# A change to a kernel

A Trainium2 kernel in raw Bass. Each change is traced through the code before it is run; then its result is given, and at the end why.

## The inputs

From the reference program:

~~~python
kernel_name = 'mk_conv_seq_d1_conv_nhwc96_23ea7d'
_drawn_inputs = setup_inputs
def setup_inputs(seed: int = 0):
    np.random.seed(seed)
    _w = jnp.asarray
    def _rec_inputs():
        import jax
        import jax.numpy as jnp
        _gk = jax.random.key(seed)
        x = -0.0002221 + 1 * jax.random.normal(jax.random.fold_in(_gk, 1), (4, 256, 256, 96), jnp.float32)
        return x
    x = _rec_inputs()
    def _L0_conv_setup():
        import jax, jax.numpy as jnp
        import numpy as np
        EMBED = 96
        HEADS = 3
        KD = EMBED // HEADS
        WIN = 8
        SHIFT = 4
        EPS = 1e-06
        def _ln(x, g, b):
            m = jnp.mean(x, axis=-1, keepdims=True)
            v = jnp.mean(jnp.square(x - m), axis=-1, keepdims=True)
            return (x - m) * jax.lax.rsqrt(v + EPS) * g + b
        key = jax.random.key(seed)
        ks = jax.random.split(key, 8)
        d = EMBED
        s = 0.02
        def rn(k, shape):
            return jax.random.normal(k, shape, jnp.float32) * s
        return {'x': jax.random.normal(ks[0], (4, 256, 256, d), jnp.float32), 'ln1_g': jnp.ones((d,), jnp.float32), 'ln1_b': jnp.zeros((d,), jnp.float32), 'wq': rn(ks[1], (d, HEADS, KD)), 'bq': jnp.zeros((HEADS, KD), jnp.float32), 'wk': rn(ks[2], (d, HEADS, KD)), 'bk': jnp.zeros((HEADS, KD), jnp.float32), 'wv': rn(ks[3], (d, HEADS, KD)), 'bv': jnp.zeros((HEADS, KD), jnp.float32), 'wo': rn(ks[4], (HEADS, KD, d)), 'bo': jnp.zeros((d,), jnp.float32), 'ln2_g': jnp.ones((d,), jnp.float32), 'ln2_b': jnp.zeros((d,), jnp.float32), 'w1': rn(ks[5], (d, 4 * d)), 'b1': jnp.zeros((4 * d,), jnp.float32), 'w2': rn(ks[6], (4 * d, d)), 'b2': jnp.zeros((d,), jnp.float32)}
    _L0_conv_all = _L0_conv_setup()
    _L0_conv_in = {k: v for k, v in _L0_conv_all.items() if k in ('ln1_g', 'ln1_b', 'wq', 'bq', 'wk', 'bk', 'wv', 'bv', 'wo', 'bo', 'ln2_g', 'ln2_b', 'w1', 'b1', 'w2', 'b2', )}
    del _L0_conv_all
    return {
        "x": x,
        "L0_conv_ln1_g": _L0_conv_in["ln1_g"],
        "L0_conv_ln1_b": _L0_conv_in["ln1_b"],
        "L0_conv_wq": _L0_conv_in["wq"],
        "L0_conv_bq": _L0_conv_in["bq"],
        "L0_conv_wk": _L0_conv_in["wk"],
        "L0_conv_bk": _L0_conv_in["bk"],
        "L0_conv_wv": _L0_conv_in["wv"],
        "L0_conv_bv": _L0_conv_in["bv"],
        "L0_conv_wo": _L0_conv_in["wo"],
        "L0_conv_bo": _L0_conv_in["bo"],
        "L0_conv_ln2_g": _L0_conv_in["ln2_g"],
        "L0_conv_ln2_b": _L0_conv_in["ln2_b"],
        "L0_conv_w1": _L0_conv_in["w1"],
        "L0_conv_b1": _L0_conv_in["b1"],
        "L0_conv_w2": _L0_conv_in["w2"],
        "L0_conv_b2": _L0_conv_in["b2"],
    }
def setup_inputs(seed=0):
    import zlib
    import numpy as np
    out = dict(_drawn_inputs(seed))
    spreads = {'L0_conv_ln1_g': (1.0, 0.6),
     'L0_conv_ln1_b': (0.0, 0.8),
     'L0_conv_bq': (0.0, 0.8),
     'L0_conv_bk': (0.0, 0.8),
     'L0_conv_bv': (0.0, 0.372),
     'L0_conv_bo': (0.0, 0.1),
     'L0_conv_ln2_g': (1.0, 0.6),
     'L0_conv_ln2_b': (0.0, 0.8),
     'L0_conv_b1': (0.0, 0.423),
     'L0_conv_b2': (0.0, 0.1)}
    factors = {'L0_conv_wq': 8.0, 'L0_conv_wk': 8.0, 'L0_conv_wv': 8.0}
    for name, (base, spread) in spreads.items():
        noise = np.random.default_rng([zlib.crc32(name.encode()), seed]).standard_normal(out[name].shape)
        drawn = base * np.exp(spread * noise) if base else spread * noise
        out[name] = jnp.asarray(drawn.astype(out[name].dtype))
    for name, factor in factors.items():
        out[name] = (out[name] * factor).astype(out[name].dtype)
    return out
~~~

## The kernel

This version passes the check below. Parts that the changes do not touch are left out, as marked.

~~~python
from contextlib import ExitStack
import concourse.bass as bass
from concourse import mybir
FP32 = mybir.dt.float32
FP32R = mybir.dt.float32r
ALU = mybir.AluOpType
ACT = mybir.ActivationFunctionType
AXIS = mybir.AxisListType
IMAGES, HEIGHT, WIDTH, C = 4, 256, 256, 96
HEADS, KD, WIN, SHIFT = 3, 32, 8, 4
F = 4 * C
FCHUNKS = F // 128
EPS = 1e-6
SCALE = KD ** -0.5
P = 128
WROWS = IMAGES * HEIGHT // WIN
UNITS = 2 * WROWS
WINDOWS = WIDTH // WIN // 2
WT = WIN * WIN
TOK = WINDOWS * WT
TILES = TOK // P
QUADS = WINDOWS // 4
BATCH = 16
BATCH_ROWS = BATCH // 2
BATCHES = UNITS // BATCH
SLOTS = 2 * BATCH
ROW = WIDTH * C
SEG = WIN * C
ONES = C
LOAD_DMAS = (2, 6)
SHARES = TOK // 2
GROUP = 4 * C
SPLIT_STEPS = ((0, 0), (1, 0), (0, 1))
PART = QUADS
def swin_block(nc, x, ln1_g, ln1_b, wq, bq, wk, bk, wv, bv, wo, bo, ln2_g, ln2_b, w1, b1, w2, b2, out):
    x_rows = x.rearrange("b (g r) w c -> (b g) r (w c)", r=SHIFT)
    out_rows = out.rearrange("b (g r) w c -> (b g) r (w c)", r=SHIFT)
    with ExitStack() as ctx:
        def sb(name, *shape, dtype=FP32):
            return ctx.enter_context(nc.sbuf_tensor(name, list(shape), dtype))
        def sb_split(name, *shape):
            return [sb(f"{name}_{half}", *shape, dtype=FP32R) for half in ("upper", "lower")]
        def sem(name):
            return ctx.enter_context(nc.semaphore(name))
        stream = sb("stream", P, SLOTS, SEG)
        normed1 = sb("normed1", P, TILES, C)
        normed2 = sb("normed2", P, TILES, C)
        hT = sb("hT", P, TOK)
        hT_split = sb_split("hT", P, TOK)
# ... lines 50 to 52 left out
        probs = sb("probs", P, 2, HEADS, 2 * PART, WT)
        probsT = sb("probsT", P, HEADS, QUADS, P)
        oT = sb("oT", P, TOK)
        h2T = sb_split("h2T", P, TOK)
        gelu = sb("gelu", P, FCHUNKS, TOK)
        qkv_raw = sb("qkv_raw", C, 3, C)
        qkv_w = sb("qkv_w", P, 3, C)
        qk_split = sb_split("qk_split", P, 2, C)
        wo_w = sb("wo_w", P, C)
        w1_raw = sb("w1_raw", C, F)
        w1_w = sb("w1_w", P, F)
        w1_split = sb_split("w1_split", P, F)
        w2_w = sb("w2_w", P, FCHUNKS, C)
        b2_all = sb("b2_all", P, C)
        ln_cols = sb("ln_cols", C, 4)
        bias_rows = sb("bias_rows", P, 3 * C + F)
        ident = sb("ident", P, P)
        eps_col = sb("eps_col", P, 1)
        stats = [sb(f"stats{i}", P, TILES, 6) for i in (1, 2)]
# ... lines 72 to 87 left out
        psum = ctx.enter_context(nc.psum_tensor("psum", [P, 8, 512], FP32))
        S_BANKS = ((0, 1, 2), (5, 6, 7))
        PT_BANKS = (3, 4, 0)
        T_BANKS = (3, 4)
        QK_BANKS = (3, 4, 2, 5)
        PV_BANKS = (0, 1)
        V_BANKS = (3, 4)
        O_BANKS = (6, 7)
        T2_BANKS = (0, 1)
        UP_BANKS = ((0, 2, 1), (3, 4, 5))
        DOWN_BANKS = (6, 7)
        weights_in = sem("weights_in")
        consts_set = sem("consts_set")
        passed = sem("passed")
        ident_zeroed = sem("ident_zeroed")
        rows_cleared = sem("rows_cleared")
        bias_folded = sem("bias_folded")
        weights_ready = sem("weights_ready")
# ... lines 106 to 109 left out
        max_step = sem("max_step")
        copy_step = sem("copy_step")
        centre_step = sem("centre_step")
        upper_step = sem("upper_step")
        split_step = sem("split_step")
        log1_step = sem("log1_step")
        log2_step = sem("log2_step")
# ... lines 117 to 137 left out
        rstd2_ready = sem("rstd2_ready")
        ln2_ready = sem("ln2_ready")
        b2_added = sem("b2_added")
        t2_done = sem("t2_done")
        h2T_copied = sem("h2T_copied")
        up_done = sem("up_done")
        gelu_done = sem("gelu_done")
        down_done = sem("down_done")
        mlp_added = sem("mlp_added")
        N_WEIGHT_DMAS = 15
        LN_STEPS = 6
        block = ctx.enter_context(nc.Block())
        def wait_apart(eng, semaphore, count):
            eng.wait_ge(semaphore, count)
            eng.sem_inc(passed, 1)
        def pieces(row, half):
# ... lines 154 to 158 left out
            for part, group in ((0, upper), (1, lower)):
# ... lines 160 to 162 left out
                else:
# ... lines 164 to 166 left out
                    yield group, 0, edge, 1, SHIFT * C, SHIFT * C
        def dram_and_sbuf(rows, row, half, slot):
            for group, col, first, n, width, at in pieces(row, half):
                dram = rows[group, :, col:col + n * width].rearrange("r (w e) -> w r e", e=width)
                yield dram, stream[first:first + 4 * n, slot, at:at + width]
        @block.sync
        def _(sp):
            for i, w in enumerate((wq, wk, wv)):
                sp.dma_start(qkv_raw[:, i, :], w.rearrange("c h d -> c (h d)")).then_inc(weights_in, 16)
            for i, b in enumerate((bq, bk, bv)):
                sp.dma_start(bias_rows[ONES:ONES + 1, i * C:(i + 1) * C],
                             b.rearrange("(a h) d -> a (h d)", a=1)).then_inc(weights_in, 16)
            sp.dma_start(bias_rows[ONES:ONES + 1, 3 * C:3 * C + F],
                         b1.rearrange("(a n) -> a n", a=1)).then_inc(weights_in, 16)
            sp.dma_start(w1_raw[:, :], w1).then_inc(weights_in, 16)
            for i, col in enumerate((ln1_g, ln1_b, ln2_g, ln2_b)):
                sp.dma_start(ln_cols[:, i:i + 1], col.rearrange("(c a) -> c a", a=1)).then_inc(weights_in, 16)
            sp.dma_start(w2_w[:, :, :], w2.rearrange("(j p) c -> p j c", p=P)).then_inc(weights_in, 16)
            sp.dma_start(b2_all[:, :], b2.partition_broadcast(P)).then_inc(weights_in, 16)
            sp.dma_start(wo_w[0:C, :], wo.rearrange("h d c -> (h d) c")).then_inc(weights_in, 16)
            def load(row, source_row, half):
                if not (isinstance(row, int) and row == 0):
                    wait_apart(sp, x_loaded[half], 16 * LOAD_DMAS[half] * row)
                slot = (2 * row + half) % SLOTS if isinstance(row, int) else (2 * row + half) & (SLOTS - 1)
                for dram, sbuf in dram_and_sbuf(x_rows, source_row, half, slot):
                    sp.dma_start(sbuf, dram).then_inc(x_loaded[half], 16)
            def store(row, half):
                wait_apart(sp, mlp_added, 2 * (2 * row + half + 1) + 1)
                slot = (2 * row + half) & (SLOTS - 1)
                for dram, sbuf in dram_and_sbuf(out_rows, row, half, slot):
                    sp.dma_start(dram, sbuf).then_inc(stored, 16)
            def store_batch(batch_row):
                with sp.Fori(0, BATCH_ROWS) as r:
                    for half in (0, 1):
                        store(batch_row + r, half)
                wait_apart(sp, stored, 16 * sum(LOAD_DMAS) * (batch_row + BATCH_ROWS))
            for half in (0, 1):
                load(0, 0, half)
            with sp.Fori(1, 2 * BATCH_ROWS) as row:
                for half in (0, 1):
                    load(row, row, half)
            with sp.Fori(0, BATCHES - 2) as b:
                store_batch(b * BATCH_ROWS)
                with sp.Fori(0, BATCH_ROWS) as r:
                    for half in (0, 1):
                        row = b * BATCH_ROWS + r + 2 * BATCH_ROWS
                        load(row, row, half)
            store_batch((BATCHES - 2) * BATCH_ROWS)
            for row, half in ((0, 0), (0, 1), (1, 0)):
                load(BATCHES * BATCH_ROWS + row, row, half)
            store_batch((BATCHES - 1) * BATCH_ROWS)
        @block.gpsimd
        def _(pool):
            nc.gpsimd.memset(ident[:, :], 0.0).then_inc(ident_zeroed, 1)
            pool.wait_ge(ident_zeroed, 1)
            nc.gpsimd.affine_select(out=ident[:, :], in_=ident[:, :], compare_op=ALU.not_equal, fill=1.0,
                                    base=0, pattern=[[-1, P]], channel_multiplier=1).then_inc(consts_set, 1)
            def normalise_probs(u, buffer):
                for h in range(HEADS):
                    if h != 1:
                        pool.wait_ge(inv_ready, 2 * u + (1 if h == 0 else 2))
                    block_h = probs[:, buffer, h, :, :]
                    inv = prob_inv[:, h, :].unsqueeze(2).to_broadcast((P, 2 * PART, WT))
                    nc.gpsimd.tensor_tensor(block_h, block_h, inv, ALU.mult).then_inc(probs_ready, 1)
            def unite_hT(u):
                pool.wait_ge(hT_copied, 2 * (u + 1))
                if not (isinstance(u, int) and u == 0):
                    pool.wait_ge(v_done, 2 * u)
                nc.gpsimd.tensor_tensor(hT[0:C, :], hT_split[0][0:C, :], hT_split[1][0:C, :], ALU.add)\
                    .then_inc(hT_united, 1)
            def normalise2(b):
                u = b * BATCH
                def per_tile(stat):
                    return stat[:, 0, :].unsqueeze(2).to_broadcast((P, TILES, C))
                pool.wait_ge(rstd2_ready, u + 1)
                nc.gpsimd.tensor_tensor(normed2[:, :, :],
                                        stream[:, u & (SLOTS - 1), :].rearrange("p (t c) -> p t c", c=C),
                                        per_tile(mean2), ALU.subtract).then_inc(centre_step, 1)
                pool.wait_ge(centre_step, b + 1)
                nc.gpsimd.tensor_tensor(normed2[:, :, :], normed2[:, :, :], per_tile(rstd2), ALU.mult)\
                    .then_inc(ln2_ready, 1)
            def add_b2(u):
                pool.wait_ge(ln2_ready, u + 1)
                now = stream[:, u & (SLOTS - 1), :].rearrange("p (t c) -> p t c", c=C)
                nc.gpsimd.tensor_tensor(now, now, b2_all[:, :].unsqueeze(1).to_broadcast((P, TILES, C)),
                                        ALU.add).then_inc(b2_added, 1)
            pool.wait_ge(weights_in, 16 * (N_WEIGHT_DMAS + 1))
            unite_hT(0)
            unite_hT(1)
            normalise_probs(0, 0)
            with pool.Fori(0, BATCHES) as b:
                batch = b * BATCH
                unite_hT(batch + 2)
                normalise_probs(batch + 1, 1)
                unite_hT(batch + 3)
                normalise2(b)
                normalise_probs(batch + 2, 0)
                with pool.Fori(1, BATCH_ROWS) as r:
                    for half in (0, 1):
                        u = batch + 2 * r + half
                        unite_hT(u + 2)
                        normalise_probs(u + 1, 1 - half)
                with pool.Fori(0, BATCH) as j:
                    add_b2(batch + j)
        @block.tensor
        def _(pe):
            pe.wait_ge(weights_in, 16 * (N_WEIGHT_DMAS + 1))
            nc.tensor.matmul(psum[ONES:ONES + 1, 0, 0:3 * C], ln_cols[:, 1:2],
                             qkv_raw[:, :, :].rearrange("c i n -> c (i n)"), start=True, stop=True)
            nc.tensor.matmul(psum[ONES:ONES + 1, 1, 0:F], ln_cols[:, 3:4], w1_raw[:, :],
                             start=True, stop=True).then_inc(bias_folded, 1)
            pe.wait_ge(weights_ready, 6)
            pe.wait_ge(consts_set, 4)
            def transpose_rows(normed, banks, g, done):
                for t in range(TILES // 2):
                    last = nc.tensor.transpose(psum[0:C, banks[g], t * P:(t + 1) * P],
                                               normed[:, g * (TILES // 2) + t, :], ident[:, :])
                last.then_inc(done, 1)
            def transpose1(u, g, steady):
                if g == 0:
                    pe.wait_ge(ln1_ready, u + 1)
                if steady:
                    pe.wait_ge(v_copied, 2 * (u - 1) + g + 1)
                transpose_rows(normed1, T_BANKS, g, t1_done)
# ... lines 291 to 303 left out
            def project_v(u):
                pe.wait_ge(hT_united, u + 1)
                for n in range(TILES):
                    if n % 4 == 0:
                        pe.wait_ge(qk_copied, 4 * u + n // 4 + 1)
                    last = nc.tensor.matmul(psum[:, V_BANKS[n // 4], (n % 4) * C:(n % 4 + 1) * C],
                                            hT[:, n * P:(n + 1) * P], qkv_w[:, 2, :],
                                            start=True, stop=True)
                    if n % 4 == 3:
                        last.then_inc(v_done, 1)
# ... lines 314 to 367 left out
            def project_qk_and_attend(u, buffer):
                project_qk(u + 2, 0, True)
                project_qk(u + 2, 1, True)
                pe.wait_ge(pt_copied, HEADS * (u + 1))
                wait_apart(pe, exp_done, 2 * HEADS * (u + 1) + 2)
                attend(0, buffer)
                attend(1, buffer)
                project_qk(u + 2, 2, True)
                attend(2, buffer)
                attend(3, buffer)
                project_qk(u + 2, 3, True)
            def project_out(u, g):
                if g == 0:
                    pe.wait_ge(oT_copied, 2 * (u + 1))
                pe.wait_ge(exp_done, 2 * HEADS * (u + 1) + 5 + g)
                for t in range(TILES // 2):
                    c = g * (TILES // 2) + t
                    last = nc.tensor.matmul(psum[:, O_BANKS[g], t * C:(t + 1) * C],
                                            oT[:, c * P:(c + 1) * P], wo_w[:, :], start=True, stop=True)
                last.then_inc(o_done, 1)
            def attention_step(u, half, first):
                score_and_transpose(u, half, first)
                project_qk_and_attend(u, half)
                project_v(u + 2)
                project_out(u, 0)
            def transpose2(u, steady):
                pe.wait_ge(ln2_ready, u + 1)
                if steady:
                    pe.wait_ge(gelu_done, 2 * FCHUNKS * u - FCHUNKS)
                for g in range(2):
                    transpose_rows(normed2, T2_BANKS, g, t2_done)
            def up(u, part, steady):
                pe.wait_ge(h2T_copied, 2 * u + 1 + part)
                if part and steady:
                    pe.wait_ge(gelu_done, 2 * FCHUNKS * u)
                for j in range(FCHUNKS):
                    if part == 0 and j == 2:
                        pe.wait_ge(h2T_copied, 2 * u + 2)
                    for step, (w, h) in enumerate(SPLIT_STEPS):
                        last = nc.tensor.matmul(psum[:, UP_BANKS[part][j], :],
                                                w1_split[w][:, j * P:(j + 1) * P],
                                                h2T[h][:, part * SHARES:(part + 1) * SHARES],
                                                start=(step == 0), stop=(step == 2))
                    last.then_inc(up_done, 1)
            def down(u, part, steady):
                pe.wait_ge(gelu_done, 2 * FCHUNKS * u + FCHUNKS * (part + 1))
                if steady:
                    pe.wait_ge(mlp_added, 2 * u + part)
                for t in range(TILES // 2):
                    c = part * (TILES // 2) + t
                    for j in range(FCHUNKS):
                        last = nc.tensor.matmul(psum[:, DOWN_BANKS[part], t * C:(t + 1) * C],
                                                gelu[:, j, c * P:(c + 1) * P], w2_w[:, j, :],
                                                start=(j == 0), stop=(j == FCHUNKS - 1))
                last.then_inc(down_done, 1)
            def mlp_step(u, first, last):
                up(u, 1, not first)
                if not last:
                    transpose2(u + 1, True)
                down(u, 0, not first)
                if not last:
                    up(u + 1, 0, True)
                down(u, 1, not first)
            for g in range(2):
                transpose1(0, g, False)
            for n in range(4):
# ... lines 434 to 444 left out
            with pe.Fori(0, BATCHES) as b:
# ... lines 446 to 449 left out
                    for half in (0, 1):
                        attention_step(batch + 2 * r + half, half, False)
                project_out(batch + BATCH - 1, 1)
                transpose2(batch, False)
                pe.wait_ge(exp_done, 2 * HEADS * (batch + BATCH + 1))
                pe.wait_ge(qk_copied, 4 * (batch + BATCH + 2))
                pe.wait_ge(v_copied, 2 * (batch + BATCH + 2))
                up(batch, 0, False)
                pe.wait_ge(attn_added, 2 * (batch + BATCH))
                mlp_step(batch, True, False)
                with pe.Fori(1, BATCH - 1) as j:
                    mlp_step(batch + j, False, False)
                mlp_step(batch + BATCH - 1, False, True)
                pe.wait_ge(gelu_done, 2 * FCHUNKS * (batch + BATCH))
        @block.scalar
        def _(act):
            def log1_of(u):
                act.wait_ge(ln1_step, LN_STEPS * (u + 1))
                nc.scalar.activation(log_var[0][:, :], sq_dev[0][:, :], ACT.Ln, bias=eps_col[:, :],
                                     scale=1.0 / C).then_inc(log1_step, 1)
            def rstd1_of(u):
                act.wait_ge(log1_step, u + 1)
                nc.scalar.activation(rstd1[:, :], log_var[0][:, :], ACT.Exp, scale=-0.5).then_inc(rstd1_ready, 1)
            def log2_of(u):
                act.wait_ge(ln2_step, LN_STEPS * (u + 1))
                nc.scalar.activation(log_var[1][:, :], sq_dev[1][:, :], ACT.Ln, bias=eps_col[:, :],
                                     scale=1.0 / C).then_inc(log2_step, 1)
            def rstd2_of(u):
                act.wait_ge(log2_step, u + 1)
                nc.scalar.activation(rstd2[:, u & (BATCH - 1), :], log_var[1][:, :], ACT.Exp, scale=-0.5)\
                    .then_inc(rstd2_ready, 1)
# ... lines 481 to 488 left out
            def copy_qk(u, n):
                act.wait_ge(qk_done, 4 * u + n + 1)
                group, which = divmod(n, 2)
                nc.scalar.activation((qT, kT)[which][:, group * SHARES:(group + 1) * SHARES],
                                     psum[0:C, QK_BANKS[n], :], ACT.Copy).then_inc(qk_copied, 1)
            def copy_probsT(u, h):
                act.wait_ge(pt_done, HEADS * u + h + 1)
                nc.scalar.activation(probsT[:, h, :, :].rearrange("p q k -> p (q k)"),
                                     psum[:, PT_BANKS[h], :], ACT.Copy).then_inc(pt_copied, 1)
            def copy_v(u, buffer):
                for g in range(2):
                    act.wait_ge(v_done, 2 * u + g + 1)
                    nc.scalar.activation(v[:, buffer, 2 * g:2 * g + 2, :, :].rearrange("p q w c -> p (q w c)"),
                                         psum[:, V_BANKS[g], 0:GROUP], ACT.Copy).then_inc(v_copied, 1)
            def exps(u, buffer, part, h):
                act.wait_ge(bias_ready, 2 * u + part + 1)
                for t in range(PART):
                    tile = PART * part + t
                    last = nc.scalar.activation(
                        probs[:, buffer, h, tile, :],
                        psum[:, S_BANKS[part][h], t * WT:(t + 1) * WT], ACT.Exp,
                        bias=exp_bias[:, h, tile:tile + 1], scale=SCALE,
                        accum_out=prob_sum[:, h, tile:tile + 1])
                last.then_inc(exp_done, 1)
            def attention_step(u, half, first):
                other = 1 - half
                copy_hT_upper(u + 2)
                act.wait_ge(inv_ready, 2 * (u + 1))
                exps(u + 1, other, 0, 0)
                copy_probsT(u, 0)
                exps(u + 1, other, 0, 1)
                copy_probsT(u, 1)
                copy_probsT(u, 2)
                if not first:
                    log2_of(u - 1)
                exps(u + 1, other, 0, 2)
                if not first:
                    rstd2_of(u - 1)
                copy_qk(u + 2, 0)
                copy_qk(u + 2, 1)
                exps(u + 1, other, 1, 0)
                exps(u + 1, other, 1, 1)
                log1_of(u + 3)
                copy_qk(u + 2, 2)
                rstd1_of(u + 3)
                copy_qk(u + 2, 3)
                exps(u + 1, other, 1, 2)
                copy_v(u + 2, half)
            def gelus(u, part):
                for j in range(FCHUNKS):
                    act.wait_ge(up_done, 2 * FCHUNKS * u + FCHUNKS * part + j + 1)
                    nc.scalar.activation(gelu[:, j, part * SHARES:(part + 1) * SHARES],
                                         psum[:, UP_BANKS[part][j], :], ACT.Gelu).then_inc(gelu_done, 1)
            act.wait_ge(rows_cleared, 5)
            act.dma_start(wo_w[ONES:ONES + 1, :], bo.rearrange("(a n) -> a n", a=1)).then_inc(weights_in, 16)
            act.wait_ge(consts_set, 4)
            nc.scalar.preload_act_table_set("natural_log_exp_and_others")
            log1_of(0)
# ... lines 547 to 562 left out
            with act.Fori(0, BATCHES) as b:
# ... lines 564 to 570 left out
                log2_of(batch + BATCH - 1)
                rstd2_of(batch + BATCH - 1)
                nc.scalar.preload_act_table_set("gelu_and_others")
                with act.Fori(0, BATCH) as j:
                    gelus(batch + j, 0)
                    gelus(batch + j, 1)
        @block.vector
        def _(dve):
            nc.vector.memset(eps_col[:, :], EPS).then_inc(consts_set, 1)
            for rows in (qkv_w[C:P, :, :], wo_w[C:P, :], w1_w[C:P, :], hT[C:P, :], oT[C:P, :]):
                nc.vector.memset(rows, 0.0).then_inc(rows_cleared, 1)
            dve.wait_ge(rows_cleared, 5)
            for t in (hT, oT):
                nc.vector.memset(t[ONES:ONES + 1, :], 1.0).then_inc(consts_set, 1)
            dve.wait_ge(weights_in, 16 * (N_WEIGHT_DMAS + 1))
            nc.vector.tensor_scalar(qkv_w[0:C, :, :].rearrange("c i n -> c (i n)"),
                                    qkv_raw[:, :, :].rearrange("c i n -> c (i n)"),
                                    ln_cols[:, 0:1], None, ALU.mult).then_inc(weights_ready, 1)
            nc.vector.tensor_scalar(w1_w[0:C, :], w1_raw[:, :], ln_cols[:, 2:3], None, ALU.mult)\
                .then_inc(weights_ready, 1)
            dve.wait_ge(bias_folded, 1)
            dve.wait_ge(consts_set, 4)
            for upper, lower in (hT_split, h2T):
                nc.vector.tensor_copy(upper[C:P, :], oT[C:P, :])
                nc.vector.tensor_tensor(lower[C:P, :], oT[C:P, :], oT[C:P, :], ALU.subtract)
            nc.vector.tensor_tensor(qkv_w[ONES:ONES + 1, :, :].rearrange("c i n -> c (i n)"),
                                    psum[ONES:ONES + 1, 0, 0:3 * C], bias_rows[ONES:ONES + 1, 0:3 * C],
                                    ALU.add).then_inc(weights_ready, 1)
            nc.vector.tensor_tensor(w1_w[ONES:ONES + 1, :], psum[ONES:ONES + 1, 1, 0:F],
                                    bias_rows[ONES:ONES + 1, 3 * C:3 * C + F], ALU.add)\
                .then_inc(weights_ready, 1)
            dve.wait_ge(weights_ready, 4)
            split = ((w1_w[:, :], [half[:, :] for half in w1_split]),
                     (qkv_w[:, 0:2, :], [half[:, :, :] for half in qk_split]))
            for whole, (upper, lower) in split:
                nc.vector.tensor_copy(upper, whole).then_inc(split_step, 1)
            dve.wait_ge(split_step, 2)
            for whole, (upper, lower) in split:
                nc.vector.tensor_tensor(lower, whole, upper, ALU.subtract).then_inc(weights_ready, 1)
            def slot_of(u):
                return u % SLOTS if isinstance(u, int) else u & (SLOTS - 1)
            def statistics(u, i, step, mean):
                at = LN_STEPS * u
                slot = slot_of(u)
# ... lines 615 to 630 left out
            def normalise(u, normed, mean, inv, ready):
                slot = slot_of(u)
                for c in range(TILES):
                    last = nc.vector.tensor_scalar(normed[:, c, :], stream[:, slot, c * C:(c + 1) * C],
                                                   mean[:, c:c + 1], inv[:, c:c + 1],
                                                   ALU.subtract, ALU.mult)
                last.then_inc(ready, 1)
            def statistics1(u, row, half):
                wait_apart(dve, x_loaded[half], 16 * LOAD_DMAS[half] * (row + 1))
                statistics(u, 0, ln1_step, mean1[:, :])
            def normalise1(u):
                dve.wait_ge(rstd1_ready, u + 1)
                normalise(u, normed1, mean1, rstd1, ln1_ready)
# ... lines 644 to 663 left out
            def invert_sums(u, first, last, steady):
                dve.wait_ge(exp_done, 2 * HEADS * u + HEADS + last)
                if steady and first == 0:
                    dve.wait_ge(probs_ready, HEADS * u)
                nc.vector.reciprocal(
                    prob_inv[:, first:last, :].rearrange("p h t -> p (h t)"),
                    prob_sum[:, first:last, :].rearrange("p h t -> p (h t)")).then_inc(inv_ready, 1)
# ... lines 671 to 678 left out
            def add_into_stream(u, banks, g, added):
                part = stream[:, slot_of(u), g * GROUP:(g + 1) * GROUP]
                nc.vector.tensor_tensor(part, part, psum[:, banks[g], 0:GROUP], ALU.add).then_inc(added, 1)
            def add_attention(u, g):
                dve.wait_ge(o_done, 2 * u + g + 1)
                add_into_stream(u, O_BANKS, g, attn_added)
            def statistics2(u):
                wait_apart(dve, attn_added, 2 * (u + 1))
                statistics(u, 1, ln2_step, mean2[:, u & (BATCH - 1), :])
            def normalise2(b, j):
                u = b * BATCH + j
                dve.wait_ge(rstd2_ready, u + 1)
                nc.vector.tensor_copy(mean2_now[:, :], mean2[:, u & (BATCH - 1), :]).then_inc(copy_step, 1)
                nc.vector.tensor_copy(rstd2_now[:, :], rstd2[:, u & (BATCH - 1), :]).then_inc(copy_step, 1)
                dve.wait_ge(copy_step, 2 * ((BATCH - 1) * b + j))
                normalise(u, normed2, mean2_now, rstd2_now, ln2_ready)
            def copy_h2T(u):
                tokens = [slice(g * SHARES, (g + 1) * SHARES) for g in range(2)]
                for g in range(2):
                    dve.wait_ge(t2_done, 2 * u + g + 1)
                    nc.vector.tensor_copy(h2T[0][0:C, tokens[g]], psum[0:C, T2_BANKS[g], :])\
                        .then_inc(upper_step, 1)
                for g in range(2):
                    dve.wait_ge(upper_step, 2 * u + g + 1)
                    nc.vector.tensor_tensor(h2T[1][0:C, tokens[g]], psum[0:C, T2_BANKS[g], :],
                                            h2T[0][0:C, tokens[g]], ALU.subtract).then_inc(h2T_copied, 1)
            def add_mlp(u):
                dve.wait_ge(b2_added, u + 1)
                for g in range(2):
                    dve.wait_ge(down_done, 2 * u + g + 1)
                    add_into_stream(u, DOWN_BANKS, g, mlp_added)
            dve.sem_inc(mlp_added, 1)
# ... lines 711 to 724 left out
            def attention_step(row, half, first):
                u = 2 * row + half
                if not first:
                    add_attention(u - 1, 1)
                maxima(u + 1, 0)
                copy_hT_lower(u + 2, 0)
                copy_hT_lower(u + 2, 1)
                if not first:
                    statistics2(u - 1)
                maxima(u + 1, 1)
                statistics1(u + 3, row + 1 + half, 1 - half)
                copy_oT(u)
                invert_sums(u + 1, 0, 2, True)
                normalise1(u + 3)
                invert_sums(u + 1, 2, 3, True)
                add_attention(u, 0)
            with dve.Fori(0, BATCHES) as b:
# ... lines 742 to 746 left out
                    for half in (0, 1):
                        attention_step(batch_row + r, half, False)
                add_attention(batch + BATCH - 1, 1)
                copy_h2T(batch)
                statistics2(batch + BATCH - 1)
                normalise2(b, 1)
                with dve.Fori(0, BATCH - 2) as j:
                    copy_h2T(batch + j + 1)
                    normalise2(b, j + 2)
                    add_mlp(batch + j)
                copy_h2T(batch + BATCH - 1)
                add_mlp(batch + BATCH - 2)
                add_mlp(batch + BATCH - 1)
_INS = ["x", "L0_conv_ln1_g", "L0_conv_ln1_b", "L0_conv_wq", "L0_conv_bq", "L0_conv_wk", "L0_conv_bk",
        "L0_conv_wv", "L0_conv_bv", "L0_conv_wo", "L0_conv_bo", "L0_conv_ln2_g", "L0_conv_ln2_b",
        "L0_conv_w1", "L0_conv_b1", "L0_conv_w2", "L0_conv_b2"]
def kernel(**inputs):
# ... lines 764 to 768 left out
    for name in _INS:
        a = np.ascontiguousarray(inputs[name])
        arrays[f"in_{name}"] = a
        args.append(nc.dram_tensor(f"in_{name}", a.shape, mybir.dt.from_np(a.dtype), kind="ExternalInput").ap())
    out = nc.dram_tensor("out", (IMAGES, HEIGHT, WIDTH, C), FP32, kind="ExternalOutput").ap()
# ... lines 774 to 777 left out
~~~

## The check

Each version is built for the chip and then run in the instruction-level simulator with its race detector on. The run must end, and the outputs must be finite and agree with the reference within bounds. A version can fail by a data race, a semaphore race, a deadlock, NaN or inf, wrong values, a read of memory that it has not written, or a refusal by the build. The simulator fills memory that was never written with NaN and refuses most reads of bytes that still belong to an earlier tile. The race detector takes semaphore waits and drains, with what follows from them, as order. Queue order serves between TensorE's matmuls and transposes, except in the row-tile case below; on another engine it does not order a compute instruction's write after an earlier compute instruction's read, whatever the distance. It also counts as data races, when nothing orders them, two engines on one PSUM bank and 32-partition quadrant, reads included; two matmuls from different row tiles of one tiling mode into one bank and quadrant; and two Pool instructions in which different Q7 cores both read or both write the same 16 partitions, the cores being counted from each operand's start partition. A wait on an engine's compute instruction covers its earlier compute instructions. Most reads of SBUF or PSUM bytes last written under another tensor's name are refused, padding included.

## Change 1, to the kernel above

~~~diff
--- before.py
+++ after.py
@@ -30,6 +30,10 @@
 LOAD_DMAS = (2, 6)
 SHARES = TOK // 2
 GROUP = 4 * C
+CB = 32
+CBLOCKS = C // CB
+CORNERS = P // CB
+CORNER_TOK = TOK // CORNERS
 SPLIT_STEPS = ((0, 0), (1, 0), (0, 1))
 PART = QUADS
 def swin_block(nc, x, ln1_g, ln1_b, wq, bq, wk, bk, wv, bv, wo, bo, ln2_g, ln2_b, w1, b1, w2, b2, out):
@@ -53,19 +57,24 @@
         probs = sb("probs", P, 2, HEADS, 2 * PART, WT)
         probsT = sb("probsT", P, HEADS, QUADS, P)
         oT = sb("oT", P, TOK)
-        h2T = sb_split("h2T", P, TOK)
-        gelu = sb("gelu", P, FCHUNKS, TOK)
-        qkv_raw = sb("qkv_raw", C, 3, C)
+        h2_turned = sb("h2_turned", P, TILES, CBLOCKS, CB)
+        h2 = [sb_split(f"h2_{i}", P, TILES, CBLOCKS, CB) for i in range(2)]
+        gelu = [sb(f"gelu{i}", P, FCHUNKS, TILES, CORNERS, CB) for i in range(2)]
+        startup = gelu[1][:, :, :, :, :].rearrange("p j t a r -> p (j t a r)")
+        w1_w = startup[:, 0:CBLOCKS * F].rearrange("p (b f) -> p b f", f=F)
+        qkv_raw = startup[0:C, CBLOCKS * F:CBLOCKS * F + 3 * C].rearrange("c (i n) -> c i n", n=C)
         qkv_w = sb("qkv_w", P, 3, C)
         qk_split = sb_split("qk_split", P, 2, C)
         wo_w = sb("wo_w", P, C)
-        w1_raw = sb("w1_raw", C, F)
-        w1_w = sb("w1_w", P, F)
-        w1_split = sb_split("w1_split", P, F)
+        w1_split = sb_split("w1_split", P, CBLOCKS, F)
+        ln2_gain = sb("ln2_gain", P, CBLOCKS)
+        ln2_shift = sb("ln2_shift", CB, CBLOCKS)
+        b1_col = sb("b1_col", P, FCHUNKS)
+        up_bias = sb("up_bias", P, FCHUNKS)
         w2_w = sb("w2_w", P, FCHUNKS, C)
         b2_all = sb("b2_all", P, C)
-        ln_cols = sb("ln_cols", C, 4)
-        bias_rows = sb("bias_rows", P, 3 * C + F)
+        ln_cols = sb("ln_cols", C, 2)
+        bias_rows = sb("bias_rows", P, 3 * C)
         ident = sb("ident", P, P)
         eps_col = sb("eps_col", P, 1)
         stats = [sb(f"stats{i}", P, TILES, 6) for i in (1, 2)]
@@ -93,8 +102,10 @@
         PV_BANKS = (0, 1)
         V_BANKS = (3, 4)
         O_BANKS = (6, 7)
-        T2_BANKS = (0, 1)
-        UP_BANKS = ((0, 2, 1), (3, 4, 5))
+        UP_BANKS = ((0, 1, 2, 3), (4, 5, 0, 1), (2, 3, 4, 5))
+        PAIRS = CORNERS // 2
+        GELUS = PAIRS * FCHUNKS
+        DOWN_PORTIONS = ((0, 3), (3, 6), (6, 8))
         DOWN_BANKS = (6, 7)
         weights_in = sem("weights_in")
         consts_set = sem("consts_set")
@@ -110,7 +121,6 @@
         max_step = sem("max_step")
         copy_step = sem("copy_step")
         centre_step = sem("centre_step")
-        upper_step = sem("upper_step")
         split_step = sem("split_step")
         log1_step = sem("log1_step")
         log2_step = sem("log2_step")
@@ -138,13 +148,14 @@
         rstd2_ready = sem("rstd2_ready")
         ln2_ready = sem("ln2_ready")
         b2_added = sem("b2_added")
-        t2_done = sem("t2_done")
-        h2T_copied = sem("h2T_copied")
+        h2_turn_done = sem("h2_turn_done")
+        h2_upper_ready = sem("h2_upper_ready")
+        h2_ready = sem("h2_ready")
         up_done = sem("up_done")
         gelu_done = sem("gelu_done")
         down_done = sem("down_done")
         mlp_added = sem("mlp_added")
-        N_WEIGHT_DMAS = 15
+        N_WEIGHT_DMAS = 21
         LN_STEPS = 6
         block = ctx.enter_context(nc.Block())
         def wait_apart(eng, semaphore, count):
@@ -176,10 +187,16 @@
             for i, b in enumerate((bq, bk, bv)):
                 sp.dma_start(bias_rows[ONES:ONES + 1, i * C:(i + 1) * C],
                              b.rearrange("(a h) d -> a (h d)", a=1)).then_inc(weights_in, 16)
-            sp.dma_start(bias_rows[ONES:ONES + 1, 3 * C:3 * C + F],
-                         b1.rearrange("(a n) -> a n", a=1)).then_inc(weights_in, 16)
-            sp.dma_start(w1_raw[:, :], w1).then_inc(weights_in, 16)
-            for i, col in enumerate((ln1_g, ln1_b, ln2_g, ln2_b)):
+            for a in range(CORNERS):
+                rows = slice(CB * a, CB * (a + 1))
+                sp.dma_start(w1_w[rows, :, :], w1.rearrange("(b c) f -> c b f", c=CB)).then_inc(weights_in, 16)
+                sp.dma_start(ln2_gain[rows, :], ln2_g.rearrange("(b c) -> c b", c=CB),
+                             allow_slow_non_contiguous=True).then_inc(weights_in, 16)
+            sp.dma_start(ln2_shift[:, :], ln2_b.rearrange("(b c) -> c b", c=CB),
+                         allow_slow_non_contiguous=True).then_inc(weights_in, 16)
+            sp.dma_start(b1_col[:, :], b1.rearrange("(j p) -> p j", p=P),
+                         allow_slow_non_contiguous=True).then_inc(weights_in, 16)
+            for i, col in enumerate((ln1_g, ln1_b)):
                 sp.dma_start(ln_cols[:, i:i + 1], col.rearrange("(c a) -> c a", a=1)).then_inc(weights_in, 16)
             sp.dma_start(w2_w[:, :, :], w2.rearrange("(j p) c -> p j c", p=P)).then_inc(weights_in, 16)
             sp.dma_start(b2_all[:, :], b2.partition_broadcast(P)).then_inc(weights_in, 16)
@@ -273,8 +290,11 @@
             pe.wait_ge(weights_in, 16 * (N_WEIGHT_DMAS + 1))
             nc.tensor.matmul(psum[ONES:ONES + 1, 0, 0:3 * C], ln_cols[:, 1:2],
                              qkv_raw[:, :, :].rearrange("c i n -> c (i n)"), start=True, stop=True)
-            nc.tensor.matmul(psum[ONES:ONES + 1, 1, 0:F], ln_cols[:, 3:4], w1_raw[:, :],
-                             start=True, stop=True).then_inc(bias_folded, 1)
+            for j in range(FCHUNKS):
+                for b in range(CBLOCKS):
+                    folded = nc.tensor.matmul(psum[:, 1, j:j + 1], w1_w[0:CB, b, j * P:(j + 1) * P],
+                                              ln2_shift[:, b:b + 1], start=(b == 0), stop=(b == CBLOCKS - 1))
+            folded.then_inc(bias_folded, 1)
             pe.wait_ge(weights_ready, 6)
             pe.wait_ge(consts_set, 4)
             def transpose_rows(normed, banks, g, done):
@@ -390,44 +410,37 @@
                 project_qk_and_attend(u, half)
                 project_v(u + 2)
                 project_out(u, 0)
-            def transpose2(u, steady):
-                pe.wait_ge(ln2_ready, u + 1)
-                if steady:
-                    pe.wait_ge(gelu_done, 2 * FCHUNKS * u - FCHUNKS)
-                for g in range(2):
-                    transpose_rows(normed2, T2_BANKS, g, t2_done)
-            def up(u, part, steady):
-                pe.wait_ge(h2T_copied, 2 * u + 1 + part)
-                if part and steady:
-                    pe.wait_ge(gelu_done, 2 * FCHUNKS * u)
+            def up(u, odd, j, free):
+                if j == 0:
+                    pe.wait_ge(h2_ready, u + 1)
+                if free:
+                    pe.wait_ge(gelu_done, GELUS * u + 2 * j - 1)
+                for b in range(CBLOCKS):
+                    for step, (w, h) in enumerate(SPLIT_STEPS):
+                        for a in range(CORNERS):
+                            rows = slice(CB * a, CB * (a + 1))
+                            last = nc.tensor.matmul(
+                                psum[:, UP_BANKS[j][a], 0:CORNER_TOK],
+                                w1_split[w][rows, b, j * P:(j + 1) * P], h2[odd][h][rows, :, b, :],
+                                start=(b == 0 and step == 0), stop=(b == CBLOCKS - 1 and step == 2))
+                last.then_inc(up_done, 1)
+            def down(u, odd, portion, steady):
+                if portion == 0:
+                    pe.wait_ge(gelu_done, GELUS * (u + 1))
+                for t in range(*DOWN_PORTIONS[portion]):
+                    part, at = divmod(t, TILES // 2)
+                    if at == 0 and steady:
+                        pe.wait_ge(mlp_added, 2 * u + part)
+                    for j in range(FCHUNKS):
+                        last = nc.tensor.matmul(psum[:, DOWN_BANKS[part], at * C:(at + 1) * C],
+                                                gelu[odd][:, j, t, :, :].rearrange("p a r -> p (a r)"),
+                                                w2_w[:, j, :], start=(j == 0), stop=(j == FCHUNKS - 1))
+                    if at == TILES // 2 - 1:
+                        last.then_inc(down_done, 1)
+            def mlp_step(u, odd, first):
                 for j in range(FCHUNKS):
-                    if part == 0 and j == 2:
-                        pe.wait_ge(h2T_copied, 2 * u + 2)
-                    for step, (w, h) in enumerate(SPLIT_STEPS):
-                        last = nc.tensor.matmul(psum[:, UP_BANKS[part][j], :],
-                                                w1_split[w][:, j * P:(j + 1) * P],
-                                                h2T[h][:, part * SHARES:(part + 1) * SHARES],
-                                                start=(step == 0), stop=(step == 2))
-                    last.then_inc(up_done, 1)
-            def down(u, part, steady):
-                pe.wait_ge(gelu_done, 2 * FCHUNKS * u + FCHUNKS * (part + 1))
-                if steady:
-                    pe.wait_ge(mlp_added, 2 * u + part)
-                for t in range(TILES // 2):
-                    c = part * (TILES // 2) + t
-                    for j in range(FCHUNKS):
-                        last = nc.tensor.matmul(psum[:, DOWN_BANKS[part], t * C:(t + 1) * C],
-                                                gelu[:, j, c * P:(c + 1) * P], w2_w[:, j, :],
-                                                start=(j == 0), stop=(j == FCHUNKS - 1))
-                last.then_inc(down_done, 1)
-            def mlp_step(u, first, last):
-                up(u, 1, not first)
-                if not last:
-                    transpose2(u + 1, True)
-                down(u, 0, not first)
-                if not last:
-                    up(u + 1, 0, True)
-                down(u, 1, not first)
+                    up(u + 1, 1 - odd, j, True)
+                    down(u, odd, j, not first)
             for g in range(2):
                 transpose1(0, g, False)
             for n in range(4):
@@ -450,17 +463,20 @@
                     for half in (0, 1):
                         attention_step(batch + 2 * r + half, half, False)
                 project_out(batch + BATCH - 1, 1)
-                transpose2(batch, False)
                 pe.wait_ge(exp_done, 2 * HEADS * (batch + BATCH + 1))
                 pe.wait_ge(qk_copied, 4 * (batch + BATCH + 2))
                 pe.wait_ge(v_copied, 2 * (batch + BATCH + 2))
-                up(batch, 0, False)
+                up(batch, 0, 0, False)
+                up(batch, 0, 1, True)
+                up(batch, 0, 2, True)
                 pe.wait_ge(attn_added, 2 * (batch + BATCH))
-                mlp_step(batch, True, False)
-                with pe.Fori(1, BATCH - 1) as j:
-                    mlp_step(batch + j, False, False)
-                mlp_step(batch + BATCH - 1, False, True)
-                pe.wait_ge(gelu_done, 2 * FCHUNKS * (batch + BATCH))
+                mlp_step(batch, 0, True)
+                with pe.Fori(0, BATCH // 2 - 1) as k:
+                    mlp_step(batch + 2 * k + 1, 1, False)
+                    mlp_step(batch + 2 * k + 2, 0, False)
+                for portion in range(FCHUNKS):
+                    down(batch + BATCH - 1, 1, portion, True)
+                pe.wait_ge(gelu_done, GELUS * (batch + BATCH))
         @block.scalar
         def _(act):
             def log1_of(u):
@@ -534,12 +550,18 @@
                 copy_qk(u + 2, 3)
                 exps(u + 1, other, 1, 2)
                 copy_v(u + 2, half)
-            def gelus(u, part):
+            def gelus(u, odd, steady):
                 for j in range(FCHUNKS):
-                    act.wait_ge(up_done, 2 * FCHUNKS * u + FCHUNKS * part + j + 1)
-                    nc.scalar.activation(gelu[:, j, part * SHARES:(part + 1) * SHARES],
-                                         psum[:, UP_BANKS[part][j], :], ACT.Gelu).then_inc(gelu_done, 1)
-            act.wait_ge(rows_cleared, 5)
+                    act.wait_ge(up_done, FCHUNKS * u + j + 1)
+                    if steady and j == 0:
+                        act.wait_ge(down_done, 2 * (u - 1))
+                    for half in range(PAIRS):
+                        bank = UP_BANKS[j][2 * half]
+                        nc.scalar.activation(
+                            gelu[odd][:, j, :, 2 * half:2 * half + 2, :].rearrange("p t a r -> p a t r"),
+                            psum[:, bank:bank + 2, 0:CORNER_TOK].rearrange("p a (t r) -> p a t r", r=CB),
+                            ACT.Gelu, bias=up_bias[:, j:j + 1]).then_inc(gelu_done, 1)
+            act.wait_ge(rows_cleared, 4)
             act.dma_start(wo_w[ONES:ONES + 1, :], bo.rearrange("(a n) -> a n", a=1)).then_inc(weights_in, 16)
             act.wait_ge(consts_set, 4)
             nc.scalar.preload_act_table_set("natural_log_exp_and_others")
@@ -571,36 +593,38 @@
                 log2_of(batch + BATCH - 1)
                 rstd2_of(batch + BATCH - 1)
                 nc.scalar.preload_act_table_set("gelu_and_others")
-                with act.Fori(0, BATCH) as j:
-                    gelus(batch + j, 0)
-                    gelus(batch + j, 1)
+                for odd in range(2):
+                    gelus(batch + odd, odd, False)
+                with act.Fori(1, BATCH // 2) as k:
+                    for odd in range(2):
+                        gelus(batch + 2 * k + odd, odd, True)
         @block.vector
         def _(dve):
             nc.vector.memset(eps_col[:, :], EPS).then_inc(consts_set, 1)
-            for rows in (qkv_w[C:P, :, :], wo_w[C:P, :], w1_w[C:P, :], hT[C:P, :], oT[C:P, :]):
+            for rows in (qkv_w[C:P, :, :], wo_w[C:P, :], hT[C:P, :], oT[C:P, :]):
                 nc.vector.memset(rows, 0.0).then_inc(rows_cleared, 1)
-            dve.wait_ge(rows_cleared, 5)
+            dve.wait_ge(rows_cleared, 4)
             for t in (hT, oT):
                 nc.vector.memset(t[ONES:ONES + 1, :], 1.0).then_inc(consts_set, 1)
             dve.wait_ge(weights_in, 16 * (N_WEIGHT_DMAS + 1))
             nc.vector.tensor_scalar(qkv_w[0:C, :, :].rearrange("c i n -> c (i n)"),
                                     qkv_raw[:, :, :].rearrange("c i n -> c (i n)"),
                                     ln_cols[:, 0:1], None, ALU.mult).then_inc(weights_ready, 1)
-            nc.vector.tensor_scalar(w1_w[0:C, :], w1_raw[:, :], ln_cols[:, 2:3], None, ALU.mult)\
-                .then_inc(weights_ready, 1)
             dve.wait_ge(bias_folded, 1)
+            for b in range(CBLOCKS):
+                scaled = nc.vector.tensor_scalar(w1_w[:, b, :], w1_w[:, b, :], ln2_gain[:, b:b + 1], None,
+                                                 ALU.mult)
+            scaled.then_inc(weights_ready, 1)
             dve.wait_ge(consts_set, 4)
-            for upper, lower in (hT_split, h2T):
-                nc.vector.tensor_copy(upper[C:P, :], oT[C:P, :])
-                nc.vector.tensor_tensor(lower[C:P, :], oT[C:P, :], oT[C:P, :], ALU.subtract)
+            nc.vector.tensor_copy(hT_split[0][C:P, :], oT[C:P, :])
+            nc.vector.tensor_tensor(hT_split[1][C:P, :], oT[C:P, :], oT[C:P, :], ALU.subtract)
             nc.vector.tensor_tensor(qkv_w[ONES:ONES + 1, :, :].rearrange("c i n -> c (i n)"),
                                     psum[ONES:ONES + 1, 0, 0:3 * C], bias_rows[ONES:ONES + 1, 0:3 * C],
                                     ALU.add).then_inc(weights_ready, 1)
-            nc.vector.tensor_tensor(w1_w[ONES:ONES + 1, :], psum[ONES:ONES + 1, 1, 0:F],
-                                    bias_rows[ONES:ONES + 1, 3 * C:3 * C + F], ALU.add)\
+            nc.vector.tensor_tensor(up_bias[:, :], psum[:, 1, 0:FCHUNKS], b1_col[:, :], ALU.add)\
                 .then_inc(weights_ready, 1)
             dve.wait_ge(weights_ready, 4)
-            split = ((w1_w[:, :], [half[:, :] for half in w1_split]),
+            split = ((w1_w[:, :, :], [half[:, :, :] for half in w1_split]),
                      (qkv_w[:, 0:2, :], [half[:, :, :] for half in qk_split]))
             for whole, (upper, lower) in split:
                 nc.vector.tensor_copy(upper, whole).then_inc(split_step, 1)
@@ -692,16 +716,18 @@
                 nc.vector.tensor_copy(rstd2_now[:, :], rstd2[:, u & (BATCH - 1), :]).then_inc(copy_step, 1)
                 dve.wait_ge(copy_step, 2 * ((BATCH - 1) * b + j))
                 normalise(u, normed2, mean2_now, rstd2_now, ln2_ready)
-            def copy_h2T(u):
-                tokens = [slice(g * SHARES, (g + 1) * SHARES) for g in range(2)]
-                for g in range(2):
-                    dve.wait_ge(t2_done, 2 * u + g + 1)
-                    nc.vector.tensor_copy(h2T[0][0:C, tokens[g]], psum[0:C, T2_BANKS[g], :])\
-                        .then_inc(upper_step, 1)
-                for g in range(2):
-                    dve.wait_ge(upper_step, 2 * u + g + 1)
-                    nc.vector.tensor_tensor(h2T[1][0:C, tokens[g]], psum[0:C, T2_BANKS[g], :],
-                                            h2T[0][0:C, tokens[g]], ALU.subtract).then_inc(h2T_copied, 1)
+            def turn_h2(u):
+                dve.wait_ge(ln2_ready, u + 1)
+                nc.vector.transpose(h2_turned[:, :, :, :].rearrange("p t b r -> p (t b r)"),
+                                    normed2[:, :, :].rearrange("p t c -> p (t c)")).then_inc(h2_turn_done, 1)
+            def split_h2(u, odd, steady):
+                if steady:
+                    dve.wait_ge(up_done, FCHUNKS * (u - 1))
+                dve.wait_ge(h2_turn_done, u + 1)
+                nc.vector.tensor_copy(h2[odd][0][:, :, :, :], h2_turned[:, :, :, :]).then_inc(h2_upper_ready, 1)
+                dve.wait_ge(h2_upper_ready, u + 1)
+                nc.vector.tensor_tensor(h2[odd][1][:, :, :, :], h2_turned[:, :, :, :], h2[odd][0][:, :, :, :],
+                                        ALU.subtract).then_inc(h2_ready, 1)
             def add_mlp(u):
                 dve.wait_ge(b2_added, u + 1)
                 for g in range(2):
@@ -747,14 +773,27 @@
                     for half in (0, 1):
                         attention_step(batch_row + r, half, False)
                 add_attention(batch + BATCH - 1, 1)
-                copy_h2T(batch)
+                turn_h2(batch)
+                split_h2(batch, 0, False)
                 statistics2(batch + BATCH - 1)
                 normalise2(b, 1)
-                with dve.Fori(0, BATCH - 2) as j:
-                    copy_h2T(batch + j + 1)
-                    normalise2(b, j + 2)
-                    add_mlp(batch + j)
-                copy_h2T(batch + BATCH - 1)
+                turn_h2(batch + 1)
+                split_h2(batch + 1, 1, False)
+                normalise2(b, 2)
+                add_mlp(batch)
+                with dve.Fori(0, BATCH // 2 - 2) as k:
+                    for odd in range(2):
+                        j = 2 * k + 2 + odd
+                        turn_h2(batch + j)
+                        split_h2(batch + j, odd, True)
+                        normalise2(b, j + 1)
+                        add_mlp(batch + j - 1)
+                turn_h2(batch + BATCH - 2)
+                split_h2(batch + BATCH - 2, 0, True)
+                normalise2(b, BATCH - 1)
+                add_mlp(batch + BATCH - 3)
+                turn_h2(batch + BATCH - 1)
+                split_h2(batch + BATCH - 1, 1, True)
                 add_mlp(batch + BATCH - 2)
                 add_mlp(batch + BATCH - 1)
 _INS = ["x", "L0_conv_ln1_g", "L0_conv_ln1_b", "L0_conv_wq", "L0_conv_bq", "L0_conv_wk", "L0_conv_bk",
~~~

### Trace

1. The hunks in order, with TOK = 1024, TILES = 8 and UNITS = 256.
- Constants: CB = 32, CBLOCKS = 3, CORNERS = 4, CORNER_TOK = 256.
- Buffers: `h2T`, `w1_raw` and the old `w1_w` go. `h2_turned`, `h2[2]`, `gelu[2]`, `ln2_gain`, `ln2_shift`, `b1_col` and `up_bias` come. `w1_w` and `qkv_raw` become views of `gelu1`.
- PSUM: `UP_BANKS` gets three rows of four banks, and `DOWN_PORTIONS` is new.
- Semaphores: `upper_step`, `t2_done` and `h2T_copied` become `h2_turn_done`, `h2_upper_ready` and `h2_ready`. N_WEIGHT_DMAS = 21.
- SP: w1 and ln2_g are loaded four times.
- PE: new bias fold, row-tiled `up`, portioned `down`, new batch tail.
- ACT: `gelus` covers bank pairs and adds a bias. `rows_cleared` is 4.
- DVE: startup scaling, `turn_h2`, `split_h2`, rewritten MLP schedule.

2. Startup counts. SP issues 3 + 3 + 4·2 + 1 + 1 + 2 + 1 + 1 + 1 = 21 DMAs. ACT's `bo` DMA is the 22nd, so `16 * (N_WEIGHT_DMAS + 1)` is exact. `rows_cleared` has four memsets. `consts_set` has 1 (eps) + 2 (ones) + 1 (Pool) = 4. `weights_ready` has qkv scale 1, w1 scale 2, qkv bias 3, `up_bias` 4 and two lower halves, making 6. PE waits for 6.

3. Aliased startup memory. `gelu1` holds 3·8·4·32 = 3072 floats. `w1_w` takes 0..1151 and `qkv_raw` 1152..1439. Can DVE scale `w1_w` in place before PE has folded it? `dve.wait_ge(bias_folded, 1)` stands before the loop, and `folded` is the last fold matmul. Can a Gelu overwrite `w1_w` early? ACT writes after `up_done`, and PE reaches `up` only after `weights_ready` 6, whose increments follow the last reads. All these bytes are written under the one name `gelu1`.

4. Bias fold. `psum[:, 1, j:j+1]` takes three matmuls with K = 32, M = 128, N = 1, using rows 0..31 only. `start=(b == 0)` at j = 1 clears the bank's bits but not column 0's finished data. All 128 partitions of columns 0..2 are written before DVE reads them. `up_bias[p, j]` is w1ᵀ·ln2_b + b1 at feature j·128+p, matching `b1_col`. ACT's read follows `weights_ready` through PE and `up_done`.

5. Transposed layout. The VectorE transpose turns each 32×32 block in place, as the Trainium skill's three transpose paths describe. Hence `h2_turned[32a+c, t, b, r]` = `normed2[32a+r, t, 32b+c]`. In `up`, row group a contracts channel c of block b, with the weight quadrant copy and gain loaded for that group, and yields tokens t·128+32a+r at column t·32+r. The gelu output puts that at `[j, t, a, r]`, and `down` reads `(a r)` as 128 tokens. The token order is right. Operands are [32, 128] and [32, 8, 32], with a 256-column output inside one bank.

6. Different row tiles into one bank. Bank 0 is a = 0 at j = 0 and a = 2 at j = 1. Is there order between them? `gelu_done >= 6u + 2j - 1`. At j = 1 this is 6u+1: the Gelu over banks 0,1 is done, and it had waited for `up_done` 3u+1. Banks 4,5 were released by 6u, within the same count. At j = 2 it is 6u+3: banks 0,1, banks 2,3 and j = 1's banks 4,5 have been read. At j = 0 it is 6u-1: the previous unit's j = 2 half 0 (banks 2,3) and j = 1 half 1 (banks 0,1) are read. Only banks 4,5 may still be in use, and j = 0 does not write them. Within one j each row tile keeps its own bank, so this PSUM rule of the Trainium skill is respected.

7. Entry into the MLP. With `transpose2` removed, do banks 0..5 hold live attention data? The waits on `exp_done` 6(batch+17), `qk_copied` and `v_copied` precede `up(batch, 0, 0, False)`. `project_out` waited for `oT_copied`, and `project_qk_and_attend` for `pt_copied`. Banks 6,7 wait for `attn_added`. The exit waits for `gelu_done` 6(batch+16). `attend` and `score_and_transpose` are partly unseen.

8. `h2_turned` on DVE. Queue order does not protect a write after a read there. `turn_h2(u+1)` overwrites what `split_h2(u)` reads. It waits for `ln2_ready` u+2, incremented by DVE's own `normalise2` issued after `split_h2(u)`, so that wait covers both reads. For batch+1: split(batch), normalise2(1), turn. Middle: split(7), normalise2(8), turn(8). End: split(14), normalise2(15), turn(15). Across batches, `statistics2` waits on DVE's own later `attn_added`.

9. `normed2` and the removed `t2_done` wait. `normalise2` of unit u+1 follows `split_h2(u)`, which waits for `h2_turn_done` u+1, so the transpose's read is over. `mean2_now` is rewritten after `turn_h2` has waited for the previous `ln2_ready`. Pool's next-batch write waits for `rstd2_ready`, descending from DVE work after the last turn. Did `t2_done` also order `sq_dev[1]` against `log2_of(batch+14)`? The remaining `o_done` wait in `add_attention(batch+15, 1)` descends from `exp_done` 6(batch+16)+6, which lies after that Ln. Nothing is lost.

10. `h2[odd]` and `gelu[odd]` reuse. `split_h2` waits for `up_done` 3(u-1), so unit u-2 has been read; u = 2 gives 3. `gelus` waits for `down_done` 2(u-1), again unit u-2. The unguarded first two units follow the old batch's `down_done` on DVE, and later PE completions on ACT.

11. Loops. The DVE body has k 0..5, j 2..13: turns 2..13, normalises 3..14, adds 1..12. The tail gives normalise 15, turns 14,15 and adds 13,14,15. PE does mlp_step 0, then 1..14, then `down` 15 with odd = 1. ACT does 0,1, then k 1..7 for 2..15. `down` signals at t = 3 and t = 7, two per unit. `mlp_added` starts at 1, so the wait 2u+part means that bank's previous sum was added.

12. Deadlock. PE `mlp_step(u)` needs `h2_ready` u+2. DVE issues split(u+1), needing only `up_done` 3u, before `add_mlp(u)`. Gelus of u+1 need `down_done` 2u, met by earlier units. `down(u)` needs `gelu_done` 6(u+1), available after up(u). No cycle appears.

13. Space. Growth: 3072 + 12288 − 8192 + 12288 − 1152 − 3072 + 6144 − 1536 + 40 = 19880 bytes. Printed tensors before the change sum to 175252, so 195132 after. The limit is about 212992, leaving 17860 for the unprinted lines. `qT`, `kT` (4096 each if they hold TOK floats) and `v` (6144, from its slices) take 14336, leaving 3524 for the small statistics. `mean2` and `rstd2` take 512 each, and the other visible names about 100 bytes or less apiece. The exact total is unseen, but it likely fits.

14. Weighing. No printed line gives a fault. The riskiest new access is row tiles sharing banks in `up`, closed by `pe.wait_ge(gelu_done, GELUS * u + 2 * j - 1)`. The residual risks are the tight space and a builder rule on the new access patterns. The forecast is that the version passes.

Verdict before the run: it passes the check (chance of passing: 83 in 100).

### Result

The version passed the check. It also gave the right result on a Trainium2 chip.

## Why change 1 passed

A near version failed with a data race:

~~~text
PsumBankConflict: PSUM bank conflict (core 0): Activation READ(psum) and the earlier PE WRITE(psum) both use PSUM bank 0, partitions 0-31, and nothing orders them: the earlier instruction is PE instruction #2483 and engine Activation is only synchronized with PE instructions through #2454.
Prior Instruction I-1996 :  PE Matmult out=[dt.float32@psum_set+256:[[4096, 128], [1, 256]]] in=[dt.float32r@h2_0_upper_set+64:[[768, 32], [96, 8], [1, 32]], dt.float32r@w1_split_lower_set+896:[[1152, 32], [1, 128]]] start_tensor_calc=False stop_tensor_calc=False tile_size=(32, 128) tile_position=(0, 0) 
[cut]
~~~

From that version to this one (the hunks that bear on the fault; one other is left out):

~~~diff
--- before.py
+++ after.py
@@ -103,5 +103,8 @@
         V_BANKS = (3, 4)
         O_BANKS = (6, 7)
-        UP_SLOTS = 2
+        UP_BANKS = ((0, 1, 2, 3), (4, 5, 0, 1), (2, 3, 4, 5))
+        PAIRS = CORNERS // 2
+        GELUS = PAIRS * FCHUNKS
+        DOWN_PORTIONS = ((0, 3), (3, 6), (6, 8))
         DOWN_BANKS = (6, 7)
         weights_in = sem("weights_in")
@@ -412,6 +415,5 @@
                     pe.wait_ge(h2_ready, u + 1)
                 if free:
-                    pe.wait_ge(gelu_done, FCHUNKS * u + j + 1 - UP_SLOTS)
-                slot = (FCHUNKS * odd + j) % UP_SLOTS
+                    pe.wait_ge(gelu_done, GELUS * u + 2 * j - 1)
                 for b in range(CBLOCKS):
                     for step, (w, h) in enumerate(SPLIT_STEPS):
@@ -419,25 +421,25 @@
                             rows = slice(CB * a, CB * (a + 1))
                             last = nc.tensor.matmul(
-                                psum[:, a, slot * CORNER_TOK:(slot + 1) * CORNER_TOK],
+                                psum[:, UP_BANKS[j][a], 0:CORNER_TOK],
                                 w1_split[w][rows, b, j * P:(j + 1) * P], h2[odd][h][rows, :, b, :],
                                 start=(b == 0 and step == 0), stop=(b == CBLOCKS - 1 and step == 2))
                 last.then_inc(up_done, 1)
-            def down(u, odd, part, steady):
-                pe.wait_ge(gelu_done, FCHUNKS * (u + 1))
-                if steady:
-                    pe.wait_ge(mlp_added, 2 * u + part)
-                for t in range(TILES // 2):
+            def down(u, odd, portion, steady):
+                if portion == 0:
+                    pe.wait_ge(gelu_done, GELUS * (u + 1))
+                for t in range(*DOWN_PORTIONS[portion]):
+                    part, at = divmod(t, TILES // 2)
+                    if at == 0 and steady:
+                        pe.wait_ge(mlp_added, 2 * u + part)
                     for j in range(FCHUNKS):
-                        last = nc.tensor.matmul(psum[:, DOWN_BANKS[part], t * C:(t + 1) * C],
-                                                gelu[odd][:, j, part * (TILES // 2) + t, :, :]
-                                                .rearrange("p a r -> p (a r)"),
+                        last = nc.tensor.matmul(psum[:, DOWN_BANKS[part], at * C:(at + 1) * C],
+                                                gelu[odd][:, j, t, :, :].rearrange("p a r -> p (a r)"),
                                                 w2_w[:, j, :], start=(j == 0), stop=(j == FCHUNKS - 1))
-                last.then_inc(down_done, 1)
+                    if at == TILES // 2 - 1:
+                        last.then_inc(down_done, 1)
             def mlp_step(u, odd, first):
-                up(u + 1, 1 - odd, 0, True)
-                up(u + 1, 1 - odd, 1, True)
-                down(u, odd, 0, not first)
-                up(u + 1, 1 - odd, 2, True)
-                down(u, odd, 1, not first)
+                for j in range(FCHUNKS):
+                    up(u + 1, 1 - odd, j, True)
+                    down(u, odd, j, not first)
             for g in range(2):
                 transpose1(0, g, False)
@@ -466,5 +468,5 @@
                 pe.wait_ge(v_copied, 2 * (batch + BATCH + 2))
                 up(batch, 0, 0, False)
-                up(batch, 0, 1, False)
+                up(batch, 0, 1, True)
                 up(batch, 0, 2, True)
                 pe.wait_ge(attn_added, 2 * (batch + BATCH))
@@ -554,9 +556,10 @@
                     if steady and j == 0:
                         act.wait_ge(down_done, 2 * (u - 1))
-                    slot = (FCHUNKS * odd + j) % UP_SLOTS
-                    nc.scalar.activation(gelu[odd][:, j, :, :, :].rearrange("p t a r -> p a t r"),
-                                         psum[:, 0:CORNERS, slot * CORNER_TOK:(slot + 1) * CORNER_TOK]
-                                         .rearrange("p a (t r) -> p a t r", r=CB),
-                                         ACT.Gelu, bias=up_bias[:, j:j + 1]).then_inc(gelu_done, 1)
+                    for half in range(PAIRS):
+                        bank = UP_BANKS[j][2 * half]
+                        nc.scalar.activation(
+                            gelu[odd][:, j, :, 2 * half:2 * half + 2, :].rearrange("p t a r -> p a t r"),
+                            psum[:, bank:bank + 2, 0:CORNER_TOK].rearrange("p a (t r) -> p a t r", r=CB),
+                            ACT.Gelu, bias=up_bias[:, j:j + 1]).then_inc(gelu_done, 1)
             act.wait_ge(rows_cleared, 4)
             act.dma_start(wo_w[ONES:ONES + 1, :], bo.rearrange("(a n) -> a n", a=1)).then_inc(weights_in, 16)
~~~

`up` writes PSUM while ScalarE still reads the previous block's result. The check counts two engines on one bank and 32-partition quadrant as a race, whatever the columns. The Trainium skill's PSUM page says the same: guard by bank × quadrant, not by address.

The near version packed two 256-column slots into each of banks 0 to 3. Its message names a PE write at `psum_set+256` with `w1_split_lower_set+896`. Since 896 = 2·384 + 128, this is b = 2, j = 1, step (1, 0), a = 0, in slot 1 of bank 0. That is the 29th of the 36 matmuls in `up`, and #2454 + 29 = #2483. So #2454 is likely the last matmul of j = 0, and the Activation likely the Gelu reading slot 0. `up(batch, 0, 1, False)` had no wait, and in steady trips `FCHUNKS * u + j + 1 - UP_SLOTS` freed a slot, not a bank.

Here `UP_BANKS` gives each block four whole banks, and the Gelu reads them in pairs. `pe.wait_ge(gelu_done, GELUS * u + 2 * j - 1)` leaves one pair outside the count: banks 4,5 before j = 0, banks 2,3 before j = 1, banks 0,1 before j = 2. None is written by that block. The same wait orders different row tiles that reuse a bank. `up(batch, 0, 1, True)` applies it at the batch's start.

The trace in hindsight. Step 6 decided it, and its counts 6u-1, 6u+1 and 6u+3 hold on recount. It examined bank reuse between row tiles and ScalarE's reads together, which is where the near version broke. Step 13's sums also hold: 175252 + 19880 = 195132 bytes; its doubt about unprinted tensors is settled by the build. The doubt in step 14 about a builder rule on the new access patterns is settled too. Step 7 rested partly on the left-out `attend` and `score_and_transpose`, and step 13 on assumed sizes of `qT` and `kT`. The chip result is reported separately and was right.

To carry over. When a change lets TensorE write ahead of the ScalarE reads of its PSUM results, list for each wait the reads still outside its count and check that none shares a bank and quadrant with the next writes; disjoint columns of one bank are not enough.
